# A change to a kernel

A Trainium2 kernel in raw Bass. Each change is traced through the code before it is run; then its result is given, and at the end why.

## The inputs

From the reference program:

~~~python
kernel_name = 'mk_seq_postln_d1_jaxref_r4_0ffbc5'
_drawn_inputs = setup_inputs
def setup_inputs(seed: int=0):
    np.random.seed(seed)
    _w = jnp.asarray
    def _L0_attn_setup():
        import math
        import jax, jax.numpy as jnp
        import numpy as np
        NUM_HEAD = 16
        EMB = 512
        HEAD_DIM = EMB // NUM_HEAD
        B, T = (2, 512)
        def get_slopes(n):
            start = 2 ** (-2 ** (-(math.log2(n) - 3)))
            return np.array([start * start ** i for i in range(n)], dtype=np.float32)
        key = jax.random.key(seed)
        ks = jax.random.split(key, 5)
        x = jax.random.normal(ks[0], (B, T, EMB), jnp.float32)
        def w(k, scale=0.02):
            return jax.random.normal(k, (EMB, EMB), jnp.float32) * scale
        return {'x': x, 'Wq': w(ks[1]), 'bq': jnp.zeros((EMB,), jnp.float32), 'Wk': w(ks[2]), 'bk': jnp.zeros((EMB,), jnp.float32), 'Wv': w(ks[3]), 'bv': jnp.zeros((EMB,), jnp.float32), 'Wo': w(ks[4], scale=0.02 / math.sqrt(24)), 'bo': jnp.zeros((EMB,), jnp.float32)}
    _L0_attn_in = _L0_attn_setup()
    def _L0_ffn_setup():
        import jax, jax.numpy as jnp
        import numpy as np
        D_MODEL = 512
        D_FF = 2048
        N_EXPERTS = 4
        B, S = (2, 512)
        key = jax.random.key(seed)
        ks = jax.random.split(key, 6)
        scale = 0.02
        return {'hidden_states': jax.random.normal(ks[0], (B, S, D_MODEL), dtype=jnp.float32), 'Wr': jax.random.normal(ks[1], (D_MODEL, N_EXPERTS), dtype=jnp.float32) * scale, 'br': jnp.zeros((N_EXPERTS,), dtype=jnp.float32), 'Wg': jax.random.normal(ks[2], (N_EXPERTS, D_MODEL, D_FF), dtype=jnp.float32) * scale, 'Wu': jax.random.normal(ks[3], (N_EXPERTS, D_MODEL, D_FF), dtype=jnp.float32) * scale, 'Wd': jax.random.normal(ks[4], (N_EXPERTS, D_FF, D_MODEL), dtype=jnp.float32) * scale}
    _L0_ffn_in = _L0_ffn_setup()
    _d = {'L0_attn_x': _L0_attn_in['x'], 'L0_attn_Wq': _L0_attn_in['Wq'], 'L0_attn_bq': _L0_attn_in['bq'], 'L0_attn_Wk': _L0_attn_in['Wk'], 'L0_attn_bk': _L0_attn_in['bk'], 'L0_attn_Wv': _L0_attn_in['Wv'], 'L0_attn_bv': _L0_attn_in['bv'], 'L0_attn_Wo': _L0_attn_in['Wo'], 'L0_attn_bo': _L0_attn_in['bo'], 'L0_ffn_Wr': _L0_ffn_in['Wr'], 'L0_ffn_br': _L0_ffn_in['br'], 'L0_ffn_Wg': _L0_ffn_in['Wg'], 'L0_ffn_Wu': _L0_ffn_in['Wu'], 'L0_ffn_Wd': _L0_ffn_in['Wd']}
    _x0 = _d['L0_attn_x']
    _d['L0_attn_x'] = jax.random.normal(jax.random.fold_in(jax.random.key(seed), 1), (4, 512, 512), dtype=_x0.dtype)
    del _x0
    return _d
def setup_inputs(seed=0):
    import zlib
    import numpy as np
    out = dict(_drawn_inputs(seed))
    spreads = {'L0_attn_bq': (0.0, 0.8),
     'L0_attn_bk': (0.0, 0.8),
     'L0_attn_bv': (0.0, 0.8),
     'L0_attn_bo': (0.0, 0.1),
     'L0_ffn_br': (0.0, 0.394)}
    factors = {'L0_attn_Wq': 8.0, 'L0_attn_Wk': 8.0, 'L0_attn_Wv': 4.601, 'L0_attn_Wo': 3.733}
    for name, (base, spread) in spreads.items():
        noise = np.random.default_rng([zlib.crc32(name.encode()), seed]).standard_normal(out[name].shape)
        drawn = base * np.exp(spread * noise) if base else spread * noise
        out[name] = jnp.asarray(drawn.astype(out[name].dtype))
    for name, factor in factors.items():
        out[name] = (out[name] * factor).astype(out[name].dtype)
    return out
~~~

## The kernel

This version passes the check below. Parts that the changes do not touch are left out, as marked.

~~~python
import math
from collections import deque
from contextlib import ExitStack
import numpy as np
import concourse.bass as bass
from concourse import mybir
F32 = mybir.dt.float32
F32R = mybir.dt.float32r
I32 = mybir.dt.int32
U32 = mybir.dt.uint32
ALU = mybir.AluOpType
ACT = mybir.ActivationFunctionType
AX_X = mybir.AxisListType.X
P = 128
NB, SEQ, D = 4, 512, 512
NH = 16
HD = D // NH
GH = P // HD
KT = D // P
QT = SEQ // P
# ... lines 21 to 23 left out
NE, FF = 4, 2048
NS = NT + NE - 1
SW = NS + NS % 2
NC = FF // P
# ... lines 28 to 31 left out
C_FULL, C_SLOT, C_TOKEN = 0, NT, NT + NS
C_QSCALE = C_TOKEN + NT
C_FIRST = C_QSCALE + KT
C_LANE = C_FIRST + SW + 1
# ... lines 36 to 41 left out
QUERY_TILES = ((3,), (0, 1), (2,))
KEY_TILES = ((2,), (0,), (1, 3))
PER_HEAD = len(QUERY_TILES)
U = NB * NH * PER_HEAD
PER_GROUP = GH * PER_HEAD
T0 = NT - QT
# ... lines 48 to 56 stand in the diff
STEPS, WORK = U + VL, U + LAG
ROW_AT = LAG - PER_HEAD
NP, NSTK, NMAX = 4, 6, 3
CENTRE = 192
UP_STEPS = (14, 18)
DOWN_WITH = {2: (0,), 3: (1,), 4: (2,), 5: (3,), 6: (4,), 7: (5,), 8: (6,), 9: (7,)}
DOWN_AFTER = (8, 9)
PAIRS = [tuple(s for s in (s0, s0 + 1) if s < NS) for s0 in range(0, NS, 2)]
NPAIR = len(PAIRS)
U_BANKS, T_BANKS, D_BANKS = (0, 1, 7), (2, 3), (4, 5, 6)
SPLIT_BY = {0: "K", 1: "Q", 3: "V", 9: "bv_wo"}
# ... lines 68 to 75 stand in the diff
    return 0 if (m + 1) * P <= FIRST[n] else 1
def spans(tiles):
    at = 0
    for i in tiles:
        yield i, at, (i + 1) * P
        at += (i + 1) * P
# ... lines 82 to 99 left out
        self.number, self.bank, self.before, self.act_number = {}, {}, {}, {}
# ... lines 101 to 107 left out
    def add(self, job, banks, bank=None):
# ... lines 109 to 112 left out
        self.bank[job] = bank
        self.before[job] = self.used.get(bank)
# ... lines 115 to 200 left out
        step = u - g * PER_GROUP
# ... lines 202 to 214 left out
        for after, parts in ((("logit", ET - 1), range(0, 2)), (("EC", 0), range(2, 10)), (("EL", 0), range(10, 11))):
# ... lines 216 to 278 left out
    for bank in range(2, 6):
# ... lines 280 to 290 left out
def build(nc, x, Wq, bq, Wk, bk, Wv, bv, Wo, bo, Wr, br, Wg, Wu, Wd,
          c_ident, c_dist, c_before, c_small, c_qscale, out):
    SLOPE = slopes()
# ... lines 294 to 297 left out
    with ExitStack() as ctx:
        ctx.enter_context(nc.allow_non_contiguous_dma(reason="small vectors laid across partitions"))
        def semaphore(name):
            return ctx.enter_context(nc.semaphore(name))
        banks = [ctx.enter_context(nc.psum_tensor(f"bank{i}", [P, 512], F32)) for i in range(8)]
# ... lines 303 to 317 left out
        row_weight = keep.put("row_weight", [P, NS], F32)
# ... lines 319 to 328 left out
        stats = keep.put("stats", [P, 2, 6], F32)
# ... lines 330 to 332 left out
        y_sum = keep.put("y_sum", [P, NPAIR], F32)
        y_mean = keep.put("y_mean", [P, NPAIR, 2], F32)
        y_mom = keep.put("y_mom", [P, NPAIR, 3], F32)
        y_var = keep.put("y_var", [P, NPAIR, 2], F32)
        y_rstd = keep.put("y_rstd", [P, NPAIR, 2], F32)
# ... lines 338 to 384 left out
        before = early.put("before", [P, P], F32)
# ... lines 386 to 411 left out
        down_w = [p2.put(f"down_{part}", [P, NE, D], F32R) for part in ("hi", "lo")]
# ... lines 413 to 428 left out
        xsT_hi = slot_tensors("xsT_hi", turned_places[0:EARLY], F32R)
        xsT_lo = slot_tensors("xsT_lo", turned_places[EARLY:], F32R)
        assert not rest_places and set(row_places + turned_places) <= set(places)
        hT_hi = p2.put("hT_hi", [P, NS, P], F32R)
        hT_lo = p2.put("hT_lo", [P, NS, P], F32R)
        silu = p2.put("silu", [P, 2, 2, P], F32)
        h_tok = p2.put("h_tok", [P, 2, 2, P], F32)
        assert ahead.at <= p2.at
        down_raw = p2.put("down_raw", [P, NDS, D], F32)
# ... lines 438 to 454 left out
        s_maxT, s_maxrow = semaphore("maxima_turned"), semaphore("maxima_copied")
# ... lines 456 to 463 left out
        s_side, s_side_act, s_side_dve = semaphore("side_done"), semaphore("side_hi_taken"), semaphore("side_taken")
# ... lines 465 to 467 left out
        s_lmean, s_lsq = semaphore("last_rows_mean"), semaphore("last_rows_squares")
# ... lines 469 to 478 left out
        s_dhi, s_dlo = semaphore("down_hi"), semaphore("down_lo")
        s_xsT, s_xsThi, s_xsTlo = semaphore("xsT"), semaphore("xsT_hi_done"), semaphore("xsT_lo_done")
        s_up, s_silu, s_h = semaphore("up_products"), semaphore("silu_done"), semaphore("h_done")
        s_hT, s_hThi, s_hTlo = semaphore("hT_done"), semaphore("hT_hi_done"), semaphore("hT_lo_done")
        s_down, s_y = semaphore("down_products"), semaphore("y_added")
        s_fst, s_fmv, s_fsq = semaphore("final_stats"), semaphore("final_moments"), semaphore("final_squares")
        s_fmean, s_fshift = semaphore("final_mean"), semaphore("final_shift")
        s_even, s_odd = semaphore("even_rows_done"), semaphore("odd_rows_done")
        s_fvar, s_frstd = semaphore("final_variance"), semaphore("final_rstd")
        s_out = semaphore("out_written")
        def done(*job):
            return plan.number[job]
# ... lines 491 to 518 left out
        routed, ranks, ROUTED = banks[6], banks[7], NT * NE
# ... lines 520 to 633 left out
        def tensor(pe):
# ... lines 635 to 640 left out
            def side(job, i0, i1):
# ... lines 642 to 660 left out
                elif kind in ("K", "Q"):
                    n, m = {"K": WK, "Q": WQ}[kind], t % GPB
                    cols = slice(m * P, (m + 1) * P)
                    if i0 == 0:
# ... lines 665 to 669 left out
                        pe.wait_ge(s_side_dve, xT_count[t // GPB])
                    mm = products(bank[:, :], lambda k: w_hi[n][:, k, cols], lambda k: w_lo[n][:, k, cols],
                                  lambda k: xT_hi[:, k, :], lambda k: xT_lo[:, k, :], range(KT), i0, i1)
                elif kind == "V":
                    half = job[2]
                    heads = slice(t * 2 * P % D, t * 2 * P % D + 2 * P)
                    if i0 == 0:
# ... lines 677 to 682 left out
                        pe.wait_ge(s_side_dve, xT_count[t * 2 // GPB])
# ... lines 684 to 706 left out
                elif kind == "OP":
                    if i0 == 0:
                        pe.wait_ge(s_side_dve, done("OT", t))
# ... lines 710 to 713 left out
                elif kind == "OP_rest":
                    pe.wait_ge(s_side_dve, done("OT_last", 0))
# ... lines 716 to 741 left out
                else:
                    w2 = wr_split[:, :, :, :].rearrange("p k s e -> p k (s e)")
                    if i0 == 0:
                        pe.wait_ge(s_side_dve, done("x1t", t))
# ... lines 746 to 775 left out
            def row_of_maxima(hd):
                pe.wait_ge(s_biased, (hd + 1) * PER_HEAD)
                pe.transpose(banks[2 + (hd + 1) % 2][0:QT, 2 * P:3 * P], neg_max[:, hd % NMAX, :], ident[:, :]).then_inc(s_maxT, 1)
            def unit_values(u):
# ... lines 780 to 783 left out
                if u % (2 * PER_GROUP) == 0:
                    pe.wait_ge(s_side_dve, max(done("V", g // 2, 0), done("V", g // 2, 1)))
# ... lines 786 to 823 left out
            for job in plan.after_loop + plan.tail:
                side(job, 0, len(cost_of(job)))
            registers = {}
            def split_rows(s):
                bank = banks[4 + s % 3]
                pe.wait_ge(s_rows[s], 16)
# ... lines 830 to 836 stand in the diff
            def up_pair(c, pr):
                idx = c * NPAIR + pr
                bank = banks[U_BANKS[idx % 3]]
                if c == 0 and pr >= EPAIR:
                    for s in (PAIRS[pr] if pr == EPAIR else ()) + (PAIRS[pr + 1] if pr + 1 < NPAIR else ()):
                        split_rows(s)
                if idx >= 3:
                    pe.wait_ge(s_h, idx - 2)
# ... lines 845 to 849 left out
                for n, s in enumerate(PAIRS[pr]):
                    if c == 0 and s < EARLY:
                        pe.wait_ge(s_side_dve, done("EX", s))
                    elif c == 0:
                        pe.wait_ge(s_xsTlo, s - EARLY + 1)
                        if s == EARLY:
                            pe.wait_ge(s_route, R_SLOT)
# ... lines 857 to 865 left out
            def transpose_pair(c, pr):
                idx = c * NPAIR + pr
                bank = banks[T_BANKS[idx % 2]]
                pe.wait_ge(s_h, idx + 1)
                if idx >= 2:
                    pe.wait_ge(s_hTlo, idx - 1)
                for n in range(len(PAIRS[pr])):
                    mm = pe.transpose(bank[:, n * P:(n + 1) * P], h_tok[:, idx % 2, n, :], ident[:, :])
                mm.then_inc(s_hT, 1)
            def down_slot(c, s):
                idx = c * NS + s
                bank = banks[D_BANKS[idx % 3]]
                pe.wait_ge(s_hTlo, c * NPAIR + s // 2 + 1)
                if idx >= 3:
                    pe.wait_ge(s_y, idx - 2)
                if s == 0:
                    pe.wait_ge(s_dlo, (c + 1) * NE)
                if c == 0 and D_BANKS[idx % 3] == 6:
                    pe.wait_ge(s_route, R_OUT)
# ... lines 885 to 889 left out
                mm.then_inc(s_down, 1)
# ... lines 891 to 896 left out
            pe.matmul(routed[:, 0:NT * NE], ones_r[:, :], hot, start=True, stop=True).then_inc(s_counts, 1)
# ... lines 898 to 900 left out
            for t in range(NT):
                if t % NB == 0:
                    pe.wait_ge(s_route, R_LANE + t // NB + 1)
                mm = pe.matmul(routed[:, ROUTED:ROUTED + 3 * SW], lane_hot[:, t, :],
                               placed[:, t, :, :].rearrange("p k s -> p (k s)"), start=(t == 0), stop=(t == NT - 1))
            mm.then_inc(s_listed, 1)
            for pr in range(1, EPAIR):
# ... lines 908 to 917 stand in the diff
                        transpose_pair(c, pr - 1)
                for s in range(s0, NS):
                    down_slot(c, s)
                    if s == s0 + 1:
                        transpose_pair(c, NPAIR - 1)
            for pr in range(NPAIR):
                up_pair(NC - 1, pr)
                if pr >= 1:
                    transpose_pair(NC - 1, pr - 1)
                for done_pr in DOWN_WITH.get(pr, ()):
                    for s in PAIRS[done_pr]:
                        down_slot(NC - 1, s)
            transpose_pair(NC - 1, NPAIR - 1)
            for pr in DOWN_AFTER:
                for s in PAIRS[pr]:
                    down_slot(NC - 1, s)
        def scalar(act):
# ... lines 935 to 941 left out
            def take(job):
# ... lines 943 to 947 left out
                if kind == "xT":
                    if t:
                        act.wait_ge(s_side, max(done("K", t * GPB - 1), done("Q", t * GPB - 1), done("V", t * GPB // 2 - 1, 1)))
# ... lines 951 to 967 left out
                elif kind == "OT":
                    n = (KT if t < T0 else KT - 1) * P
                    act.wait_ge(s_side, done("OP", t - 1) if t else done("bv_wo", 0))
                    hi = act.activation(oT_hi[:, :, :].rearrange("p k n -> p (k n)")[:, 0:n], bank[:, 0:n], ACT.Copy)
                elif kind == "OT_last":
                    act.wait_ge(s_side, done("OP", NT - 1))
# ... lines 974 to 976 left out
                else:
                    if t:
                        act.wait_ge(s_side, done("logit", t - (2 if t > T0 else 1)))
                    hi = act.activation(x1T_hi[x1T_at(t)][:, :, :].rearrange("p k n -> p (k n)"), bank[:, :], ACT.Copy)
                hi.then_inc(s_side_act, 1)
            def copy_row(hd):
# ... lines 983 to 989 left out
                act.activation(max_row[:, hd % 2, :], banks[2 + (hd + 1) % 2][0:QT, 2 * P:3 * P], ACT.Identity,
                               scale=1.0 / SLOPE[hd % NH], bias=row_shift[0:QT, 0:1]).then_inc(s_maxrow, 1)
# ... lines 992 to 1006 left out
            def head_copied(hd):
# ... lines 1008 to 1010 left out
                act.activation(pvT[:, :], banks[4 + hd % 2][0:VW, :], ACT.Copy).then_inc(s_pvT, 1)
# ... lines 1012 to 1017 left out
            def split_up(c, e):
                idx = c * NE + e
                act.wait_ge(s_upraw[idx % NUPS], 32 * (idx // NUPS + 1))
                if c:
                    act.wait_ge(s_up, c * NPAIR)
# ... lines 1023 to 1042 left out
            act.wait_ge(s_side_dve, done("Q", 0))
# ... lines 1044 to 1066 left out
            def row_squares(n):
                act.wait_ge(s_side_dve, done("OP_rest", T0 + n))
                act.activation(y_mean[:, n, 0:1], y_sum[:, n:n + 1], ACT.Copy, scale=-1.0 / D).then_inc(s_lmean, 1)
                act.activation(y_mean[:, n, 1:2], y_sum[:, n:n + 1], ACT.Copy, scale=-D ** -1.5).then_inc(s_lmean, 1)
                act.wait_ge(s_lmean, 2 * n + 2)
                act.activation(res[:, 0, :], x1_row(T0 + n), ACT.Square, scale=D ** -0.5, bias=y_mean[:, n, 1:2],
                               accum_out=y_mom[:, n, 2:3]).then_inc(s_lsq, 1)
# ... lines 1074 to 1086 left out
            def split_rows(s):
                act.wait_ge(s_xsT, s - EARLY + 1)
                act.activation(xsT_hi[s][:, :], banks[4 + s % 3][:, :], ACT.Copy).then_inc(s_xsThi, 1)
            def split_down(c, e):
                idx = c * NE + e
                act.wait_ge(s_downraw[idx % NDS], 16 * (idx // NDS + 1))
                if c:
                    act.wait_ge(s_down, c * NS)
                act.activation(down_w[0][:, e, :], down_raw[:, idx % NDS, :], ACT.Copy).then_inc(s_dhi, 1)
            def gate_pair(c, pr):
                idx, m = c * NPAIR + pr, len(PAIRS[pr])
                gu = banks[U_BANKS[idx % 3]][:, 0:m * 2 * P].rearrange("p (s g f) -> p s g f", s=m, g=2)
                act.wait_ge(s_up, idx + 1)
                if idx >= 2:
                    act.wait_ge(s_h, idx - 1)
                act.activation(silu[:, idx % 2, 0:m, :], gu[:, :, 0, :], ACT.Silu).then_inc(s_silu, 1)
            def transposed_pair(c, pr):
                idx, m = c * NPAIR + pr, len(PAIRS[pr])
                act.wait_ge(s_hT, idx + 1)
                if c:
                    act.wait_ge(s_down, c * NS)
                act.activation(hT_hi[:, 2 * pr:2 * pr + m, :].rearrange("p s f -> p (s f)"),
                               banks[T_BANKS[idx % 2]][:, 0:m * P], ACT.Copy).then_inc(s_hThi, 1)
            def final_squares(pr):
                if len(PAIRS[pr]) == 2:
                    s = PAIRS[pr][1]
                    act.wait_ge(s_y, (NC - 1) * NS + s + 1)
                    act.activation(y_mean[:, pr, 0:1], y_sum[:, pr:pr + 1], ACT.Copy, scale=-1.0 / D).then_inc(s_fmean, 1)
                    act.activation(y_mean[:, pr, 1:2], y_sum[:, pr:pr + 1], ACT.Copy, scale=-D ** -1.5).then_inc(s_fmean, 1)
                    act.wait_ge(s_fmean, 2 * pr + 2)
                    act.activation(squares[:, :], y[s][:, :], ACT.Square, scale=D ** -0.5, bias=y_mean[:, pr, 1:2],
                                   accum_out=y_mom[:, pr, 2:3]).then_inc(s_fsq, 1)
            def final_row(pr):
                if len(PAIRS[pr]) == 2:
                    s = PAIRS[pr][1]
                    act.wait_ge(s_frstd, pr + 1)
                    act.activation(y_shift[:, pr:pr + 1], y_mean[:, pr, 0:1], ACT.Copy,
                                   scale=y_rstd[:, pr, 1:2]).then_inc(s_fshift, 1)
                    act.wait_ge(s_fshift, pr + 1)
                    act.activation(y[s][:, :], y[s][:, :], ACT.Identity, scale=y_rstd[:, pr, 1:2],
                                   bias=y_shift[:, pr:pr + 1]).then_inc(s_odd, 1)
# ... lines 1128 to 1134 left out
            for c in range(NC):
                pr0 = 0 if c else EPAIR
                for pr in range(pr0, NPAIR):
# ... lines 1138 to 1140 left out
                    if c == NC - 1:
# ... lines 1142 to 1144 left out
                        for done_pr in DOWN_WITH.get(pr - 1, ()):
                            if done_pr == 0:
                                act.wait_ge(s_uplo, up_pool_count(NC - 1, NE - 1))
                                act.wait_ge(s_uplo_dve, NC - 1)
# ... lines 1149 to 1171 left out
        def vector(dve):
            def split_weight(n):
                cols = columns(n, 0)
                dve.wait_ge(s_whi, w_count[n, 0])
                dve.tensor_tensor(w_lo[n][:, :, cols], w_raw[:, n, :, cols], w_hi[n][:, :, cols].bitcast(F32),
                                  ALU.subtract).then_inc(s_wlo, 1)
            def take(job):
# ... lines 1179 to 1184 left out
                if kind == "xT":
                    rows = slice(job[2] * P, (job[2] + 1) * P)
                    lo = dve.tensor_tensor(xT_lo[:, :, rows], bank[:, :].rearrange("p (k n) -> p k n", k=KT),
                                           xT_hi[:, :, rows].bitcast(F32), ALU.subtract)
                elif kind in ("K", "Q"):
                    n, m = {"K": WK, "Q": WQ}[kind], t % GPB
                    lo = dve.scalar_tensor_tensor(qk[:, LOW[n], :], bank[:, :], bias_col[:, n, m:m + 1],
                                                  qk[:, HIGH[n], :].bitcast(F32), ALU.add, ALU.subtract)
                elif kind == "V":
                    j = slice(2 * job[2], 2 * job[2] + 2)
                    lo = dve.tensor_tensor(v[:, t % 2, j, :, HD + 1:VW],
                                           bank[:, :].rearrange("p (j h d) -> p j h d", j=2, h=2 * GH),
                                           v[:, t % 2, j, :, 0:HD].bitcast(F32), ALU.subtract)
                elif kind == "bv_wo":
                    dve.wait_ge(s_const2, 16 * 5)
                    lo = dve.tensor_tensor(bo_row[:, :], bank[:, :], bo_row[:, :], ALU.add)
                elif kind in ("OT", "OT_last"):
                    n = (KT if kind == "OT_last" or t < T0 else KT - 1) * P
                    lo = dve.tensor_tensor(oT_lo[:, :, :].rearrange("p k n -> p (k n)")[:, 0:n], bank[:, 0:n],
                                           oT_hi[:, :, :].rearrange("p k n -> p (k n)")[:, 0:n].bitcast(F32), ALU.subtract)
                elif kind in ("OP", "OP_rest"):
                    dve.wait_ge(s_xbo, t + 1)
                    if kind == "OP_rest":
                        dve.wait_ge(s_side_dve, done("OP", t))
                    elif NX <= t < T0:
                        dve.wait_ge(s_x1[t % NX], x1_count(t - NX))
                        dve.wait_ge(s_side, done("x1t", t - NX))
# ... lines 1212 to 1214 left out
                    else:
                        lo = dve.tensor_tensor(x1_row(t), bank[:, :], residual(t), ALU.add)
# ... lines 1217 to 1220 left out
                elif kind == "EX":
                    lo = dve.tensor_tensor(xsT_lo[t][:, :], bank[:, :], xsT_hi[t][:, :].bitcast(F32), ALU.subtract)
                elif kind == "x1t":
                    lo = dve.tensor_tensor(x1T_lo[x1T_at(t)][:, :, :].rearrange("p k n -> p (k n)"), bank[:, :],
                                           x1T_hi[x1T_at(t)][:, :, :].rearrange("p k n -> p (k n)").bitcast(F32), ALU.subtract)
                else:
                    dve.tensor_tensor(logits[:, t, :], bank[:, 0:NE], br_row[:, :], ALU.add).then_inc(s_logit0, 1)
                    dve.wait_ge(s_logit0, t + 1)
                    lo = dve.tensor_tensor(logits[:, t, :], bank[:, NE:2 * NE], logits[:, t, :], ALU.add)
                lo.then_inc(s_side_dve, 1)
            def moments(t):
                dve.wait_ge(s_side_dve, done("OP", t))
                dve.bn_stats(stats[:, t % 2, :], x1_row(t)).then_inc(s_st, 1)
                dve.wait_ge(s_st, t + 1)
                dve.bn_aggr(mv[:, t % 2, :], stats[:, t % 2, :]).then_inc(s_mv, 1)
            def normalise(t):
                dve.wait_ge(s_rstd, t + 1)
                dve.tensor_scalar(x1_row(t), x1_row(t), mv[:, t % 2, 0:1], rstd[:, t % 2, 1:2],
                                  ALU.subtract, ALU.mult).then_inc(s_ln, 1)
            def unit_biased(u):
# ... lines 1241 to 1246 left out
                for i, at, width in spans(QUERY_TILES[n]):
                    bi = dve.tensor_tensor_reduce(
                        out=banks[u % 2][:, at:at + width], in0=banks[u % 2][:, at:at + width], in1=dist[:, SEQ - width:SEQ],
                        scale=-SLOPE[hd % NH], scalar=3e38, op0=ALU.add, op1=ALU.min,
                        accum_out=neg_max[:, hd % NMAX, i:i + 1])
# ... lines 1252 to 1276 left out
            def route_ahead(part):
                a_max, a_at, a_slots, a_lane = (a_row[:, n, :] for n in range(4))
                hot = hot_pad[:, NT - 1:NT - 1 + ET, :]
                if part == 0:
                    dve.wait_ge(s_side_dve, done("logit", ET - 1))
                    ahead_step(dve.tensor_reduce(a_max, logits[:, 0:ET, :], AX_X, ALU.max))
                    ahead_step(dve.tensor_tensor(a_own[:, :, :], logits[:, 0:ET, :],
                                                 a_max.unsqueeze(2).to_broadcast([P, ET, NE]), ALU.is_equal))
                    ahead_step(dve.tensor_tensor(a_pos[:, :, :], a_own[:, :, :],
                                                 hot_order[:, :].unsqueeze(1).to_broadcast([P, ET, NE]), ALU.mult))
                elif part == 1:
                    ahead_step(dve.tensor_reduce(a_max, a_pos[:, :, :], AX_X, ALU.max))
# ... lines 1289 to 1294 stand in the diff
                                                 small[:, C_FULL + 1:C_FULL + 1 + ET].unsqueeze(1).to_broadcast([P, NE, ET]), ALU.is_ge))
                    ahead_step(dve.tensor_reduce(a_ends[:, :], whole, AX_X, ALU.add))
                elif part == 3:
                    for j in range(1, NE):
                        ahead_step(dve.tensor_tensor(a_ends[:, j:j + 1], a_ends[:, j:j + 1], a_ends[:, j - 1:j], ALU.add))
                    ahead_step(dve.tensor_scalar(a_ends[:, :], a_ends[:, :], float(EARLY), None, ALU.min))
                elif part == 4:
                    ahead_step(dve.memset(a_begins[:, 0:1], 0.0))
                    ahead_step(dve.tensor_scalar(a_begins[:, 1:NE], a_ends[:, 0:NE - 1], float(P), None, ALU.mult))
                    ahead_step(dve.scalar_tensor_tensor(a_size[:, :], a_ends[:, :], float(P), a_begins[:, :], ALU.mult, ALU.subtract))
                    ahead_step(dve.tensor_scalar(a_rest[:, :], a_size[:, :], -1.0, float(EARLY * P), ALU.mult, ALU.add))
                elif part == 5:
                    ahead_step(dve.tensor_tensor(a_own[:, :, :], a_rank[:, 0, :, :],
                                                 a_size[:, :].unsqueeze(1).to_broadcast([P, ET, NE]), ALU.is_lt))
                    ahead_step(dve.tensor_tensor(a_own[:, :, :], a_own[:, :, :], hot.bitcast(F32), ALU.mult))
# ... lines 1310 to 1365 left out
            def last_normalise(t):
                dve.wait_ge(s_rstd, t + 1)
                dve.tensor_scalar(x1_row(t), x1_row(t), y_mean[:, t - T0, 0:1], rstd[:, t % 2, 1:2],
                                  ALU.add, ALU.mult).then_inc(s_ln, 1)
            take(("OP_rest", T0))
            for t in range(T0 + 1, NT):
                take(("OP_rest", t))
                last_normalise(t - 1)
            take(("x1t", T0))
# ... lines 1375 to 1380 stand in the diff
                instruction.then_inc(s_route, 1)
                dve.wait_ge(s_route, steps[0])
            dve.wait_ge(s_side_dve, done("logit", NT - 1))
            step(dve.tensor_reduce(mx, logits[:, :, :], AX_X, ALU.max))
            step(dve.tensor_tensor(rt(EQ), logits[:, :, :], mx.unsqueeze(2).to_broadcast([P, NT, NE]), ALU.is_equal))
            step(dve.tensor_tensor(rt(DIFF), logits[:, :, :], mx.unsqueeze(2).to_broadcast([P, NT, NE]), ALU.subtract))
            assert steps[0] == R_DIFF
            step(dve.tensor_tensor(rt(POS), rt(EQ), hot_order[:, :].unsqueeze(1).to_broadcast([P, NT, NE]), ALU.mult))
# ... lines 1389 to 1419 left out
            step(dve.tensor_tensor(rt(POS), rt(POS), hot_f, ALU.mult))
            step(dve.tensor_reduce(position, rt(POS), AX_X, ALU.add))
            step(dve.tensor_tensor(inside[:, :, :], position.unsqueeze(2).to_broadcast([P, NT, SW + 1]),
                                   small[:, C_FIRST:C_FIRST + SW + 1].unsqueeze(1).to_broadcast([P, NT, SW + 1]), ALU.is_ge))
            step(dve.tensor_reduce(slots_to, inside[:, :, :], AX_X, ALU.add))
            step(dve.scalar_tensor_tensor(lane_of, slots_to, -float(P), position, ALU.mult, ALU.add))
            step(dve.tensor_tensor(inside[:, :, 0:SW], inside[:, :, 0:SW], inside[:, :, 1:SW + 1], ALU.subtract))
            assert steps[0] == R_PLACE
            step(dve.tensor_tensor(placed[:, :, 0, :], inside[:, :, 0:SW],
                                   small[:, C_TOKEN:C_TOKEN + NT].unsqueeze(2).to_broadcast([P, NT, SW]), ALU.mult))
            assert steps[0] == R_LANE
            for n in range(QT):
                tiles = slice(n * NB, (n + 1) * NB)
# ... lines 1433 to 1441 stand in the diff
                                   a_ends[:, 0:NE - 1].unsqueeze(1).to_broadcast([P, EARLY, NE - 1]), ALU.is_ge))
            step(dve.tensor_tensor(past[:, EARLY:NS, :],
                                   small[:, C_SLOT + EARLY:C_SLOT + NS].unsqueeze(2).to_broadcast([P, NS - EARLY, NE - 1]),
                                   last_ends[:, 0:NE - 1].unsqueeze(1).to_broadcast([P, NS - EARLY, NE - 1]), ALU.is_ge))
            past_sum = route[:, FULL, :, :].rearrange("p t e -> p (t e)")[:, 0:NS]
# ... lines 1447 to 1522 stand in the diff
                            split_rows(s)
                    if pr < 2 and c == NC - 1:
                        split_down(c, 2 * pr)
                        split_down(c, 2 * pr + 1)
                    gate_pair(c, pr)
                    if pr > pr0:
                        transposed_pair(c, pr - 1)
                    if pr < NE and 0 < c < NC - 1:
                        split_down(c, pr)
                    if c == NC - 1:
                        for done_pr in DOWN_WITH.get(pr - 1, ()):
                            final_row(done_pr)
                        for done_pr in DOWN_WITH.get(pr, ()):
                            final_pair(done_pr)
                for s in range(s0, NS if c + 1 < NC else 0):
                    if s == s0:
                        dve.wait_ge(s_uphi, (c + 1) * NE * KT + 1)
                        dve.tensor_tensor(up_w[1][0][:, 0, :],
                                          up_raw[:, (c + 1) * NE % NUPS, 0, :, :].rearrange("p g f -> p (g f)"),
                                          up_w[0][0][:, 0, :].bitcast(F32), ALU.subtract).then_inc(s_uplo_dve, 1)
# ... lines 1543 to 1552 left out
        def gpsimd(pool):
# ... lines 1554 to 1562 left out
            def scale_q(part):
                cols = columns(WQ, part)
                pool.wait_ge(s_w[WQ, part], 16)
                pool.tensor_tensor(w_raw[:, WQ, :, cols], w_raw[:, WQ, :, cols],
                                   qscale[:, cols].unsqueeze(1).to_broadcast([P, KT, cols.stop - cols.start]),
                                   ALU.mult).then_inc(s_wq, 1)
            def split_weight(n):
                cols = columns(n, 1)
                pool.wait_ge(s_whi, w_count[n, 1])
                pool.tensor_tensor(w_lo[n][:, :, cols], w_raw[:, n, :, cols], w_hi[n][:, :, cols].bitcast(F32),
                                   ALU.subtract).then_inc(s_wlo1, 1)
# ... lines 1574 to 1576 left out
            pool.tensor_tensor(bias_col[:, 1, :], bias_col[:, 1, :], small[:, C_QSCALE:C_QSCALE + KT],
                               ALU.mult).then_inc(s_bq, 1)
# ... lines 1579 to 1581 left out
            pool.tensor_scalar(row_shift[:, :], small[:, C_TOKEN:C_TOKEN + 1], -float(P), float(P + CENTRE),
                               ALU.mult, ALU.add).then_inc(s_keyset, 1)
# ... lines 1584 to 1590 left out
            pool.tensor_tensor(w_lo[WO][:, :, :], w_raw[:, WO, :, :], w_hi[WO][:, :, :].bitcast(F32),
                               ALU.subtract).then_inc(s_wo, 1)
# ... lines 1593 to 1595 left out
            pool.tensor_tensor(wr_split[:, :, 1, :], wr[:, :, :], wr_split[:, :, 0, :].bitcast(F32),
                               ALU.subtract).then_inc(s_wr, 1)
# ... lines 1598 to 1603 left out
            pool.tensor_scalar(causal[:, :], causal[:, :], -1.0, -MASKED, ALU.add, ALU.mult).then_inc(s_keyset, 1)
# ... lines 1605 to 1609 left out
            pool.tensor_tensor(oT_lo[:, :, :], bv_cols, oT_hi[:, :, :].bitcast(F32), ALU.subtract).then_inc(s_bv, 1)
            def add_bias_to_x(b, j):
                if j == 0:
                    pool.wait_ge(s_side_dve, max(done("bv_wo", 0), xT_count[b]))
# ... lines 1614 to 1625 left out
            def head_values(hd):
# ... lines 1627 to 1633 left out
                if b >= 2 and g % GPB == 0 and h == 0:
                    pool.wait_ge(s_side, done("OT", (b - 2) * QT + QT - 1))
                pool.tensor_tensor(o_tok[:, b % 2, :, m * P + h * HD:m * P + (h + 1) * HD], pv_sum[:, hd % 2, :, :],
                                   row_inv[:, hd % 2, :].unsqueeze(2).to_broadcast([P, QT, HD]), ALU.mult).then_inc(s_o, 1)
            def unit_low(u):
                n = sum(width for _, _, width in key_spans(KEY_TILES[u % PER_HEAD]))
                pool.wait_ge(s_pThi, u + 1)
                pool.tensor_tensor(pT_lo[:, u % NP, 0:n], probs[:, u % NP, 0:n],
                                   pT_hi[:, u % NP, 0:n].bitcast(F32), ALU.subtract).then_inc(s_pTlo, 1)
            def split_up(c, e, parts=range(KT)):
                idx = c * NE + e
                for k in parts:
# ... lines 1646 to 1648 left out
                    pool.tensor_tensor(up_w[1][k][:, e, :], up_raw[:, idx % NUPS, k, :, :].rearrange("p g f -> p (g f)"),
                                       up_w[0][k][:, e, :].bitcast(F32), ALU.subtract).then_inc(s_uplo, 1)
            def gather_ahead(s):
                if s == 0:
                    pool.wait_ge(s_side_dve, done("EL", 0))
# ... lines 1654 to 1696 left out
            for n in range(2):
                pool.tensor_tensor(placed[:, :, 1 + n, :], inside[:, :, 0:SW],
                                   weight_split[:, n, :].bitcast(F32).unsqueeze(2).to_broadcast([P, NT, SW]),
                                   ALU.mult).then_inc(s_placed, 1)
            pool.wait_ge(s_route, R_ROWS)
# ... lines 1702 to 1745 left out
def constants():
    p, c = np.arange(P)[:, None], np.arange(SEQ)[None, :]
    dist = np.where(c - (SEQ - P) > p, MASKED, c - (SEQ - 1)).astype(np.float32)
    scale = np.array([1.0 / (math.sqrt(HD) * s) for s in slopes()], np.float32)
# ... lines 1750 to 1778 left out
~~~

## The check

Each version is built for the chip and then run in the instruction-level simulator with its race detector on. The run must end, and the outputs must be finite and agree with the reference within bounds. A version can fail by a data race, a semaphore race, a deadlock, NaN or inf, wrong values, a read of memory that it has not written, or a refusal by the build. The simulator fills memory that was never written with NaN and refuses most reads of bytes that still belong to an earlier tile.

## Change 1, to the kernel above

~~~diff
--- before.py
+++ after.py
@@ -48,9 +48,10 @@
 LAST = NB - 1
 DONE = (GPB - 1) * GH
 AHEAD = 6
-EARLY = 6
+EARLY = 4
 ET = EARLY + NE - 1
 EPAIR = EARLY // 2
+EDOWN = 3
 A_HOT, A_PLACED, A_SLOT = 5, 28, 31
 NUPS, NDS, NX = 2, 4, 3
 LAG, VL = 7, 10
@@ -68,8 +69,8 @@
 EQ, DIFF, EXPD, MAX, POS, TILES, TMP, W, FULL, PAST = range(10)
 R_DIFF, R_HOT, R_COUNT, R_PLACE, R_LANE = 3, 6, 11, 33, 34
 R_ROWS = R_LANE + QT + 1
-R_SLOT = R_ROWS + 5
-R_OUT = R_SLOT + 4
+R_SLOT = R_ROWS + 7
+R_OUT = R_SLOT + 2
 def columns(n, part):
     return slice(FIRST[n], D) if part else slice(0, FIRST[n])
 def part_of(n, m):
@@ -830,7 +831,7 @@
                 if s >= EARLY + 3:
                     pe.wait_ge(s_xsTlo, s - EARLY - 2)
                 else:
-                    pe.wait_ge(s_y, EARLY)
+                    pe.wait_ge(s_y, s % 3 + 1)
                 for k in range(KT):
                     mm = pe.transpose(bank[:, k * P:(k + 1) * P], y[s][:, k * P:(k + 1) * P], ident[:, :])
                 mm.then_inc(s_xsT, 1)
@@ -908,10 +909,10 @@
                 up_pair(0, pr)
                 transpose_pair(0, pr - 1)
             transpose_pair(0, EPAIR - 1)
-            for s in range(EARLY):
+            for s in range(EDOWN):
                 down_slot(0, s)
             for c in range(NC - 1):
-                pr0, s0 = (0, 0) if c else (EPAIR, EARLY)
+                pr0, s0 = (0, 0) if c else (EPAIR, EDOWN)
                 for pr in range(pr0, NPAIR):
                     up_pair(c, pr)
                     if pr > pr0:
@@ -1289,6 +1290,7 @@
                     ahead_step(dve.tensor_tensor(hot, a_pos[:, :, :], a_max.unsqueeze(2).to_broadcast([P, ET, NE]), ALU.is_equal))
                     assert ahead_steps[0] == A_HOT
                 elif part == 2:
+                    dve.wait_ge(s_side_dve, done("EC", 0))
                     ahead_step(dve.tensor_reduce(a_count[:, :], a_rank[:, 1, :, :].rearrange("p t e -> p e t"), AX_X, ALU.add))
                     whole = a_pos[:, :, :].rearrange("p t e -> p (t e)").rearrange("p (e t) -> p e t", e=NE)
                     ahead_step(dve.tensor_tensor(whole, a_count[:, :].unsqueeze(2).to_broadcast([P, NE, ET]),
@@ -1375,6 +1377,60 @@
             last_normalise(NT - 1)
             for job in plan.tail[2 + QT:]:
                 take(job)
+            def split_rows(s):
+                dve.wait_ge(s_xsThi, s - EARLY + 1)
+                dve.tensor_tensor(xsT_lo[s][:, :], banks[4 + s % 3][:, :], xsT_hi[s][:, :].bitcast(F32),
+                                  ALU.subtract).then_inc(s_xsTlo, 1)
+            def split_down(c, e):
+                idx = c * NE + e
+                dve.wait_ge(s_dhi, idx + 1)
+                dve.tensor_tensor(down_w[1][:, e, :], down_raw[:, idx % NDS, :], down_w[0][:, e, :].bitcast(F32),
+                                  ALU.subtract).then_inc(s_dlo, 1)
+            def gate_pair(c, pr):
+                idx, m = c * NPAIR + pr, len(PAIRS[pr])
+                gu = banks[U_BANKS[idx % 3]][:, 0:m * 2 * P].rearrange("p (s g f) -> p s g f", s=m, g=2)
+                dve.wait_ge(s_silu, idx + 1)
+                if idx >= 2:
+                    dve.wait_ge(s_hT, idx - 1)
+                for n, s in enumerate(PAIRS[pr]):
+                    hh = dve.scalar_tensor_tensor(h_tok[:, idx % 2, n, :], gu[:, n, 1, :], row_weight[:, s:s + 1],
+                                                  silu[:, idx % 2, n, :], ALU.mult, ALU.mult)
+                hh.then_inc(s_h, 1)
+            def transposed_pair(c, pr):
+                idx, m = c * NPAIR + pr, len(PAIRS[pr])
+                dve.wait_ge(s_hThi, idx + 1)
+                dve.tensor_tensor(hT_lo[:, 2 * pr:2 * pr + m, :].rearrange("p s f -> p (s f)"),
+                                  banks[T_BANKS[idx % 2]][:, 0:m * P],
+                                  hT_hi[:, 2 * pr:2 * pr + m, :].rearrange("p s f -> p (s f)").bitcast(F32),
+                                  ALU.subtract).then_inc(s_hTlo, 1)
+            def add_down(c, s):
+                idx = c * NS + s
+                dve.wait_ge(s_down, idx + 1)
+                if c:
+                    dve.wait_ge(s_y, idx - NS + 1)
+                dve.tensor_tensor(y[s][:, :], banks[D_BANKS[idx % 3]][:, :], y[s][:, :], ALU.add).then_inc(s_y, 1)
+            def final_pair(pr):
+                c = NC - 1
+                for s in PAIRS[pr]:
+                    idx = c * NS + s
+                    if s % 2 == 0:
+                        add_down(c, s)
+                    else:
+                        dve.wait_ge(s_down, idx + 1)
+                        dve.wait_ge(s_y, idx - NS + 1)
+                        dve.tensor_tensor_reduce(out=y[s][:, :], in0=banks[D_BANKS[idx % 3]][:, :], in1=y[s][:, :],
+                                                 scale=1.0, scalar=0.0, op0=ALU.add, op1=ALU.add,
+                                                 accum_out=y_sum[:, pr:pr + 1]).then_inc(s_y, 1)
+                s = PAIRS[pr][0]
+                dve.wait_ge(s_y, c * NS + s + 1)
+                dve.bn_stats(stats[:, pr % 2, :], y[s][:, :]).then_inc(s_fst, 1)
+                dve.wait_ge(s_fst, pr + 1)
+                dve.bn_aggr(y_mom[:, pr, 0:2], stats[:, pr % 2, :]).then_inc(s_fmv, 1)
+            def final_row(pr):
+                s = PAIRS[pr][0]
+                dve.wait_ge(s_frstd, pr + 1)
+                dve.tensor_scalar(y[s][:, :], y[s][:, :], y_mom[:, pr, 0:1], y_rstd[:, pr, 0:1],
+                                  ALU.subtract, ALU.mult).then_inc(s_even, 1)
             steps = [0]
             def step(instruction):
                 steps[0] += 1
@@ -1433,9 +1489,14 @@
                 dve.tensor_tensor(lane_hot[:, tiles, :], small[:, C_LANE:C_LANE + P].unsqueeze(1).to_broadcast([P, NB, P]),
                                   lane_of[:, tiles].unsqueeze(2).to_broadcast([P, NB, P]), ALU.is_equal).then_inc(s_route, 1)
                 steps[0] += 1
+            for e in range(NE):
+                split_down(0, e)
             dve.wait_ge(s_listed, 1)
             step(dve.tensor_scalar(row_token[:, :], number, -1.0, 0.0, ALU.add, ALU.max))
             assert steps[0] == R_ROWS
+            step(dve.tensor_copy(row_weight[:, :], routed[:, ROUTED + SW:ROUTED + SW + NS]))
+            step(dve.tensor_tensor(row_weight[:, :], row_weight[:, :], routed[:, ROUTED + 2 * SW:ROUTED + 2 * SW + NS], ALU.add))
+            gate_pair(0, 0)
             past = route[:, PAST, :, :].rearrange("p t e -> p (t e)")[:, 0:NS * (NE - 1)].rearrange("p (s e) -> p s e", e=NE - 1)
             step(dve.tensor_scalar(last_ends, ends, float(EARLY), None, ALU.add))
             step(dve.tensor_tensor(past[:, 0:EARLY, :], small[:, C_SLOT:C_SLOT + EARLY].unsqueeze(2).to_broadcast([P, EARLY, NE - 1]),
@@ -1447,76 +1508,17 @@
             step(dve.tensor_reduce(past_sum, past, AX_X, ALU.add))
             step(dve.tensor_scalar(slot_expert[:, :], past_sum, float(2 * P), None, ALU.mult))
             assert steps[0] == R_SLOT
-            step(dve.tensor_copy(row_weight[:, :], routed[:, ROUTED + SW:ROUTED + SW + NS]))
-            step(dve.tensor_tensor(row_weight[:, :], row_weight[:, :], routed[:, ROUTED + 2 * SW:ROUTED + 2 * SW + NS], ALU.add))
             step(dve.tensor_scalar(found, number, 0.0, float(TRASH), ALU.is_equal, ALU.mult))
             step(dve.scalar_tensor_tensor(out_token[:, :], number, -1.0, found, ALU.add, ALU.add))
             assert steps[0] == R_OUT
-            def split_rows(s):
-                dve.wait_ge(s_xsThi, s - EARLY + 1)
-                dve.tensor_tensor(xsT_lo[s][:, :], banks[4 + s % 3][:, :], xsT_hi[s][:, :].bitcast(F32),
-                                  ALU.subtract).then_inc(s_xsTlo, 1)
-            def split_down(c, e):
-                idx = c * NE + e
-                dve.wait_ge(s_dhi, idx + 1)
-                dve.tensor_tensor(down_w[1][:, e, :], down_raw[:, idx % NDS, :], down_w[0][:, e, :].bitcast(F32),
-                                  ALU.subtract).then_inc(s_dlo, 1)
-            def gate_pair(c, pr):
-                idx, m = c * NPAIR + pr, len(PAIRS[pr])
-                gu = banks[U_BANKS[idx % 3]][:, 0:m * 2 * P].rearrange("p (s g f) -> p s g f", s=m, g=2)
-                dve.wait_ge(s_silu, idx + 1)
-                if idx >= 2:
-                    dve.wait_ge(s_hT, idx - 1)
-                for n, s in enumerate(PAIRS[pr]):
-                    hh = dve.scalar_tensor_tensor(h_tok[:, idx % 2, n, :], gu[:, n, 1, :], row_weight[:, s:s + 1],
-                                                  silu[:, idx % 2, n, :], ALU.mult, ALU.mult)
-                hh.then_inc(s_h, 1)
-            def transposed_pair(c, pr):
-                idx, m = c * NPAIR + pr, len(PAIRS[pr])
-                dve.wait_ge(s_hThi, idx + 1)
-                dve.tensor_tensor(hT_lo[:, 2 * pr:2 * pr + m, :].rearrange("p s f -> p (s f)"),
-                                  banks[T_BANKS[idx % 2]][:, 0:m * P],
-                                  hT_hi[:, 2 * pr:2 * pr + m, :].rearrange("p s f -> p (s f)").bitcast(F32),
-                                  ALU.subtract).then_inc(s_hTlo, 1)
-            def add_down(c, s):
-                idx = c * NS + s
-                dve.wait_ge(s_down, idx + 1)
-                if c:
-                    dve.wait_ge(s_y, idx - NS + 1)
-                dve.tensor_tensor(y[s][:, :], banks[D_BANKS[idx % 3]][:, :], y[s][:, :], ALU.add).then_inc(s_y, 1)
-            def final_pair(pr):
-                c = NC - 1
-                for s in PAIRS[pr]:
-                    idx = c * NS + s
-                    if s % 2 == 0:
-                        add_down(c, s)
-                    else:
-                        dve.wait_ge(s_down, idx + 1)
-                        dve.wait_ge(s_y, idx - NS + 1)
-                        dve.tensor_tensor_reduce(out=y[s][:, :], in0=banks[D_BANKS[idx % 3]][:, :], in1=y[s][:, :],
-                                                 scale=1.0, scalar=0.0, op0=ALU.add, op1=ALU.add,
-                                                 accum_out=y_sum[:, pr:pr + 1]).then_inc(s_y, 1)
-                s = PAIRS[pr][0]
-                dve.wait_ge(s_y, c * NS + s + 1)
-                dve.bn_stats(stats[:, pr % 2, :], y[s][:, :]).then_inc(s_fst, 1)
-                dve.wait_ge(s_fst, pr + 1)
-                dve.bn_aggr(y_mom[:, pr, 0:2], stats[:, pr % 2, :]).then_inc(s_fmv, 1)
-            def final_row(pr):
-                s = PAIRS[pr][0]
-                dve.wait_ge(s_frstd, pr + 1)
-                dve.tensor_scalar(y[s][:, :], y[s][:, :], y_mom[:, pr, 0:1], y_rstd[:, pr, 0:1],
-                                  ALU.subtract, ALU.mult).then_inc(s_even, 1)
-            gate_pair(0, 0)
-            for e in range(NE):
-                split_down(0, e)
             for pr in range(1, EPAIR):
                 gate_pair(0, pr)
                 transposed_pair(0, pr - 1)
             transposed_pair(0, EPAIR - 1)
-            for s in range(EARLY):
+            for s in range(EDOWN):
                 add_down(0, s)
             for c in range(NC):
-                pr0, s0 = (0, 0) if c else (EPAIR, EARLY)
+                pr0, s0 = (0, 0) if c else (EPAIR, EDOWN)
                 for pr in range(pr0, NPAIR):
                     if c == 0:
                         for s in (PAIRS[pr] if pr == pr0 else ()) + (PAIRS[pr + 1] if pr + 1 < NPAIR else ()):
~~~

### Trace

1. The hunks, in order.
 - Constants: `EARLY` 6 to 4, so `ET` 9 to 7 and `EPAIR` 3 to 2; new `EDOWN = 3`.
 - `R_SLOT` becomes `R_ROWS + 7`, and `R_OUT` becomes `R_SLOT + 2`.
 - PE `split_rows`: the wait `s_y >= EARLY` becomes `s % 3 + 1`, guarding banks 4, 5, 6.
 - PE down products: chunk 0's early part is slots 0 to 2, and the later part starts at 3.
 - DVE `route_ahead` part 2: new wait on `s_side_dve` for `EC`.
 - DVE helper definitions move up; they issue nothing there.
 - DVE routing tail: `split_down(0, e)` moves ahead of `s_listed`. The two `row_weight` steps and `gate_pair(0, 0)` move ahead of the `past` steps.
 - DVE `add_down` uses `EDOWN`, matching PE.

2. Sizes. NT = 16, NS = 16 + 4 - 1 = 19, SW = 20, NPAIR = 10. Is ET = 7 enough for four full early slots? Seven tiles hold 896 tokens. If four experts each leave at most 127 over, 896 - 508 = 388 tokens lie in full tiles, more than 3 x 128 = 384. The count is a whole number of tiles, so it is at least 4. The late part has 2048 - 512 = 1536 tokens, needing at most 12 + 3 = 15 slots. Total: 4 + 15 = 19 = NS.

3. Step counts. After `assert steps[0] == R_ROWS`: row_weight copy 1, row_weight add 2, `last_ends` 3, `past[0:EARLY]` 4, `past[EARLY:NS]` 5, reduce 6, `slot_expert` 7. This equals `R_SLOT`. Then `found` and `out_token` give +2, which equals `R_OUT`. Each `step` ends in `dve.wait_ge(s_route, steps[0])`, so `row_weight` has landed before `gate_pair(0, 0)` reads it as a pointer scalar. The Trainium skill's Vector engine page warns that the DRAIN does not protect exactly this read; the semaphore wait does.

4. Does PE still protect `routed` in bank 6? The DVE reads `number` from it up to `out_token`. The first down product there is idx 2, with `if c == 0 and D_BANKS[idx % 3] == 6: pe.wait_ge(s_route, R_OUT)`. That covers row_weight, found and out_token alike. Bank 7 (`ranks`) is next written by `up_pair(0, 2)`, which PE now issues after that same wait. It closes.

5. Early pipeline banks. Down slots 0, 1, 2 use banks 4, 5, 6, and `add_down` raises `s_y` to 1, 2, 3. PE then enters `up_pair(0, 2)` and splits slots 4, 5, 6, 7:
 - s = 4: bank 5, waits `s_y >= 2`; slot 1 was added.
 - s = 5: bank 6, waits `s_y >= 3`; slot 2 was added.
 - s = 6: bank 4, waits `s_y >= 1`; slot 0 was added.
 - s = 7: `s >= EARLY + 3`, bank 5, waits `s_xsTlo >= 1`, which is slot 4's split.
 - A middle trip, s = 12: bank 4, waits `s_xsTlo >= 6`, which is slot 9, bank 4.
 - Last, s = 18: bank 4, waits 12, which is slot 15, bank 4.
 All bank users match. ACT's read precedes DVE's because DVE waits `s_xsThi`.

6. The later down products. `down_slot(0, 3)` has idx 3, bank 4, and waits only `s_y >= 1`. Could slot 18's transpose in bank 4 still be read? Before it, `up_pair(0, 9)` waits `s_xsTlo >= 18 - 4 + 1 = 15`, the final split. PE proceeds past that only when bank 4 is free. Slots 4 and 5 use banks 5 and 6 with `s_y >= 2` and 3; slot 6 waits 4. Good.

7. Is `hT` ready for an odd split point? Slot 2 waits `s_hTlo >= 2`, and pair 1 was transposed by `transpose_pair(0, EPAIR - 1)`. Slot 3 waits 2 also. In the loop, `transpose_pair(0, 9)` is issued at s = 4, while slot 4 waits only 3. Slot 18 waits 10, and its transpose is issued by then. DVE's adds also start at 3; the part of that loop which takes pair 9 is left out, but `s0` is shared. `idx = c * NS + s` still runs 0 to 18 without gap or repetition, so later chunk waits such as `s_down >= c * NS` keep their meaning.

8. Does moving DVE work create a cycle? `split_down(0, e)` waits `s_dhi >= e + 1` from ACT. The ACT lines that issue chunk 0's early work are left out. If ACT first gates pair 0 it waits `s_up >= 1`. PE's `up_pair(0, 0)` cannot stand after the `s_listed` matmuls, since `for pr in range(1, EPAIR)` follows directly, so it is issued before them. ACT's gate 0 has no `s_h` wait (idx < 2). PE's listing matmuls need `s_route` up to `R_LANE + 4`, incremented before `split_down`, and Pool's `s_placed`. No printed edge leads from them to `s_dlo`. The down-weight load's own waits are left out.

9. `gate_pair(0, 0)` ahead of `R_SLOT`: it waits `s_silu >= 1` only. PE asks for `R_SLOT` at `s == EARLY` = 4, first met in `up_pair(0, 2)`, after the early pairs. DVE reaches `R_SLOT` without PE doing slot 4. PE's `down_slot(0, 2)` waits `R_OUT`, reached before DVE's gate 1. Gate 1 waits on `s_silu >= 2`, and PE issues `up_pair(0, 1)` before the downs. No cycle.

10. Do the earlier writes to `h_tok` and `down_w[1]` overwrite live routing data? After them DVE still reads `a_ends`, `ends`, `small` and `number`; PE may still read `lane_hot` and `placed` while `down_w[1]` is written. `assert ahead.at <= p2.at` suggests that `ahead` may lie under part of `p2`, but its base and the place of `a_ends` are left out. ACT's writes of `silu` and `down_w[0]` carry no printed wait on the late route steps, which speaks for separate bytes without proving it. This stays open.

11. The new wait in part 2. Parts 2 to 9 are planned after `("EC", 0)`, so `take(("EC", 0))` stands earlier on DVE and its increment is reachable. The wait makes the rank data complete before `a_rank[:, 1]` is reduced. This can only add order.

12. Shapes and places. `whole` covers ET x NE = 28 elements both ways. `turned_places[0:EARLY]` and `[EARLY:]` follow the constant, while the formation of `rest_places` is left out. The middle ahead parts that must count to 28 and 31 are also left out; the printed ones depend on NE, not ET: 5, then 3, 4, 4. For s < 4, x rows come through `EX`; slots 4 and 5 now go through `s_rows` and `split_rows`, indexed by `s - EARLY + 1` on every printed engine.

13. Weighing. No printed line fails. The bank handover and route counts are recomputed correctly, and the new self-wait is satisfiable. The riskiest new access is the transpose of slot 4 into bank 5 straight after three down products, closed by `pe.wait_ge(s_y, s % 3 + 1)`. Remaining doubt lies in the left-out placement of `a_ends`, `placed` and `lane_hot` against `h_tok` and `down_w`, and in left-out parts that depend on `EARLY`. A clean run is expected, with a race through shared bytes as the next likeliest result.

Verdict before the run: it passes the check (chance of passing: 73 in 100).

### Result

The version passed the check. It also gave the right result on a Trainium2 chip.

## Why change 1 passed

A near version failed with a data race:

~~~text
PsumBankConflict: PSUM bank conflict (core 0): PE WRITE(bank5) and the earlier DVE READ(bank5) both use PSUM bank 5, partitions 0-31, and nothing orders them: the earlier instruction is DVE instruction #1127 and engine PE is only synchronized with DVE instructions through #1126.
Prior Instruction I-27551 : DVE TensorTensor wait:S[down_products]>=2 out=[dt.float32@y1_146_set:[[512, 128], [1, 512]]] in=[dt.float32@bank5_set:[[512, 128], [1, 512]], dt.float32@y1_146_set:[[512, 128], [1, 512]]] op=AluOpType.add  update:S[y_added]++1
[cut]
~~~

From that version to this one:

~~~diff
--- before.py
+++ after.py
@@ -832,5 +832,5 @@
                     pe.wait_ge(s_xsTlo, s - EARLY - 2)
                 else:
-                    pe.wait_ge(s_y, min(EDOWN, s - EARLY + 1))
+                    pe.wait_ge(s_y, s % 3 + 1)
                 for k in range(KT):
                     mm = pe.transpose(bank[:, k * P:(k + 1) * P], y[s][:, k * P:(k + 1) * P], ident[:, :])
~~~

The easiest place to break is the first late row transpose. `EDOWN = 3` leaves down slots 0, 1 and 2 in banks 4, 5 and 6. PE then runs `split_rows(4)`, whose bank is `banks[4 + s % 3]`, bank 5. Its last reader is `add_down(0, 1)`, which raises `s_y` to 2. The line `pe.wait_ge(s_y, s % 3 + 1)` asks for exactly 2. Slot 5 (bank 6) asks for 3 and slot 6 (bank 4) asks for 1, each the count of the add that frees its bank. From slot 7 on, `s_xsTlo` hands the banks over.

The near version's `min(EDOWN, s - EARLY + 1)` gives 1 for slot 4, so only the bank 4 add is waited for. Its message names a PE write to bank 5 against the DVE add that waits `S[down_products]>=2`, the idx 1 add. PE was synchronized only through #1126, likely the idx 0 add. By the same count slot 5 would have asked for 2 where bank 6 needs 3; the message shows no such pair.

The deciding rule, from the Trainium skill's PSUM page and the message, is that two engines' accesses to one bank and quadrant must be ordered. The kernel before the change waited for `s_y` to reach `EARLY`, 6, so all six early adds were done.

The trace in hindsight. The forecast was right. Step 5 decided it: it matched slots 4, 5 and 6 to banks 5, 6 and 4 and to `s_y` counts 2, 3 and 1, and step 13 named that slot 4 transpose as the riskiest access. The route counts in step 3 (+7, then +2) and the late bank handover in step 6 recount correctly.

Step 10 rested on left-out placements of `a_ends`, `placed` and `lane_hot`. The pass shows no reported conflict with the earlier `h_tok` and `down_w[1]` writes, without showing the layout. Steps 8 and 12 left unseen the down-weight load waits, ACT's issue order and the middle ahead parts; the clean run settles those for this version.

To carry over. When a change alters how many products go through rotating PSUM banks before another job takes them over, compute for each first job its bank and the semaphore count of that bank's last reader; a count by order of arrival can free the wrong bank.
